# A change to a kernel

A Trainium2 kernel in Tile for eight cores. Each change is traced through the code before it is run; then its result is given, and at the end why.

## The inputs

From the reference program:

~~~python
kernel_name = 'mk_prb_d1_jaxref_r4_728603'
~~~

The reference program's inputs, by name, type and shape, before any split over the cores:

~~~text
L0_attn_x: bfloat16 [16, 1024, 256]
L0_attn_log_A: bfloat16 [256, 32]
L0_attn_B_w: bfloat16 [32, 256]
L0_attn_B_b: bfloat16 [32]
L0_attn_C_w: bfloat16 [32, 256]
L0_attn_C_b: bfloat16 [32]
L0_attn_D_skip: bfloat16 [256]
L0_attn_dt_w: bfloat16 [256, 256]
L0_attn_dt_b: bfloat16 [256]
L0_ffn_wg: bfloat16 [256, 8]
L0_ffn_w1: bfloat16 [8, 256, 1024]
L0_ffn_b1: bfloat16 [8, 1024]
L0_ffn_w2: bfloat16 [8, 1024, 256]
L0_ffn_b2: bfloat16 [8, 256]
~~~

## The kernel

This version passes the check below. Lines that stand in the diff are not repeated here, as marked.

~~~python
import numpy as np
import concourse.bass as bass
import concourse.tile as tile
from concourse import mybir
from concourse.kernels.custom_comms.mesh import tile_mesh_allgather_device
BF = mybir.dt.bfloat16
F32 = mybir.dt.float32
I32 = mybir.dt.int32
U32 = mybir.dt.uint32
ACTF = mybir.ActivationFunctionType
OP = mybir.AluOpType
AX = mybir.AxisListType
NCORE = 8
S = 1024
D = 256
NST = 32
E = 8
H = 1024
NT = 16
CAP = 4096
NSLOT_T = 39
NG = 4
GN = NST // NG
def input_shard_spec():
    return {"L0_attn_x": (("core_a", "core_b", "hbm"), None, None)}
def kernel(tc: tile.TileContext, ins: dict, outs: list) -> None:
    nc = tc.nc
    x = ins["L0_attn_x"]
    out = outs[0]
    groups = [list(range(NCORE))]
    eye = np.eye(128, dtype=np.float32)
    ident_d = nc.inline_tensor(eye, name="c_ident")
    upper_d = nc.inline_tensor(np.triu(np.ones((128, 128), np.float32), 1), name="c_upper")
    sel_d = nc.inline_tensor(
        np.kron(np.eye(8, dtype=np.float32), np.ones((1, 128), np.float32)), name="c_sel"
    )
    iota8_d = nc.inline_tensor(np.arange(8, dtype=np.float32)[None, :], name="c_iota8")
    iotaj_d = nc.inline_tensor(
        np.repeat(np.arange(40, dtype=np.float32), 8)[None, :], name="c_iotaj"
    )
    before_d = nc.inline_tensor(np.tril(np.ones((8, 8), np.float32), -1), name="c_before")
    from contextlib import ExitStack
    with ExitStack() as stk:
# ... lines 44 to 52 stand in the diff
        psY = stk.enter_context(tc.psum_pool(name="psY", bufs=1))
        psM = stk.enter_context(tc.psum_pool(name="psM", bufs=2))
        def mtile(shape, dt=F32):
            return psM.tile(shape, dt, name="m", tag="m")
        nc.scalar.preload_act_table_set("natural_log_exp_and_others")
        x_sb = big.tile([128, NT, D], BF, name="x_sb")
        for s in range(2):
            for q in range(2):
                eng = nc.sync if q == 0 else nc.scalar
                lo = s * 8 + q * 4
                eng.dma_start(
                    out=x_sb[:, lo : lo + 4, :],
                    in_=x[s, q * 512 : (q + 1) * 512, :].rearrange("(i p) d -> p i d", p=128),
                )
        ident = cst.tile([128, 128], BF, name="ident")
# ... lines 68 to 75 stand in the diff
        nc.sync.dma_start(out=iotaj[:], in_=iotaj_d[0:1, :].rearrange("o (j e) -> o j e", e=8))
        pid = nc.sync.partition_id()
        before = cst.tile([128, 8], F32, name="before")
        nc.sync.dma_start(
            out=before[:],
            in_=before_d[bass.ds(pid, 1), :].partition_broadcast(128).rearrange("p o e -> p (o e)"),
        )
        ones = cst.tile([128, 128], BF, name="ones")
        nc.vector.memset(ones[:], 1.0)
        dtw = tmp.tile([128, 2, D], BF, name="dtw", bufs=1)
        nc.scalar.dma_start(out=dtw[:], in_=ins["L0_attn_dt_w"][:, :].rearrange("(k p) d -> p k d", p=128))
        bcw = tmp.tile([64, D], BF, name="bcw", bufs=1)
        nc.scalar.dma_start(out=bcw[0:32, :], in_=ins["L0_attn_B_w"][:, :])
        nc.scalar.dma_start(out=bcw[32:64, :], in_=ins["L0_attn_C_w"][:, :])
        wg = cst.tile([128, 2, E], BF, name="wg")
        nc.sync.dma_start(out=wg[:], in_=ins["L0_ffn_wg"][:, :].rearrange("(k p) e -> p k e", p=128))
        dtb = cst.tile([128, 2], BF, name="dtb")
        nc.sync.dma_start(out=dtb[:], in_=ins["L0_attn_dt_b"][:].rearrange("(k p) -> p k", p=128))
        dsk = cst.tile([128, 2], BF, name="dsk")
        nc.sync.dma_start(out=dsk[:], in_=ins["L0_attn_D_skip"][:].rearrange("(k p) -> p k", p=128))
        cb = cst.tile([32, 1], BF, name="cb")
        nc.sync.dma_start(out=cb[:], in_=ins["L0_attn_C_b"][:].rearrange("(p o) -> p o", o=1))
        bb = cst.tile([128, NST], BF, name="bb")
        nc.sync.dma_start(
            out=bb[:],
            in_=ins["L0_attn_B_b"][:].rearrange("(o n) -> o n", o=1).partition_broadcast(128).rearrange("p o n -> p (o n)"),
        )
        logA = tmp.tile([128, 2, NST], BF, name="logA", bufs=1)
        nc.sync.dma_start(out=logA[:], in_=ins["L0_attn_log_A"][:, :].rearrange("(k p) n -> p k n", p=128))
        negA = cst.tile([128, 2, NST], F32, name="negA")
        nc.scalar.activation(negA[:], logA[:], ACTF.Exp)
        nc.vector.tensor_scalar(negA[:], negA[:], -1.0, None, OP.mult)
        dtb_f = cst.tile([128, 2], F32, name="dtb_f")
        nc.vector.tensor_copy(dtb_f[:], dtb[:])
        cb_f = cst.tile([32, 1], F32, name="cb_f")
        nc.vector.tensor_copy(cb_f[:], cb[:])
        eps = cst.tile([128, 1], F32, name="eps")
        nc.vector.memset(eps[:], 1e-5)
        wT = cst.tile([128, 2, D], BF, name="wT")
        bcT = cst.tile([128, 2, 64], BF, name="bcT")
        pt = mtile([128, 2, D], BF)
        for k in range(2):
            for m in range(2):
                nc.tensor.transpose(pt[:, k, m * 128 : (m + 1) * 128], dtw[:, m, k * 128 : (k + 1) * 128], ident[:])
        nc.scalar.copy(wT[:], pt[:])
        pt = mtile([128, 2, 64], BF)
        for k in range(2):
            nc.tensor.transpose(pt[:, k, :], bcw[:, k * 128 : (k + 1) * 128], ident[0:64, 0:64])
        nc.scalar.copy(bcT[:], pt[:])
        diagD = cst.tile([128, 2, 128], BF, name="diagD")
        dsk_f = cst.tile([128, 2], F32, name="dsk_f")
        nc.vector.tensor_copy(dsk_f[:], dsk[:])
        for k in range(2):
            nc.vector.tensor_scalar(diagD[:, k, :], ident[:], dsk_f[:, k : k + 1], None, OP.mult)
        mv = cst.tile([128, NT, 2], F32, name="mv")
# ... lines 131 to 223 stand in the diff
                out=dg[:],
                in_=b_sb[:, s * 8 : (s + 1) * 8, n : n + 1].to_broadcast([128, 8, 128]),
                pattern=[[0, 8], [1, 128]],
                compare_op=OP.is_equal,
                fill=0.0,
# ... lines 229 to 239 stand in the diff
                    lhsT=wTok[:, s * 8 + j, hf * 128 : (hf + 1) * 128],
                    rhs=dg[:, j, :],
# ... lines 242 to 277 stand in the diff
                    nc.tensor.matmul(
                        pl[:, j, :], lhsT=xT[:, k, j * 128 : (j + 1) * 128], rhs=wg[:, k, :], start=k == 0, stop=k == 1
# ... lines 280 to 428 stand in the diff
            nc.scalar.copy(o[:], p[:])
# ... lines 430 to 493 stand in the diff
~~~

## The check

Each version is built for the chip and then run in the instruction-level simulator with its race detector on. The run must end, and the outputs must be finite and agree with the reference within bounds. A version can fail by a data race, a semaphore race, a deadlock, NaN or inf, wrong values, a read of memory that it has not written, or a refusal by the build. The simulator fills memory that was never written with NaN and refuses most reads of bytes that still belong to an earlier tile. Tile gives a tile its slot at its first write; tiles of one tag take their slots in the order in which the code first writes them, while other ready work may be reordered; a deadlock over slots is found when the kernel is built.

## Change 1, to the kernel above

~~~diff
--- before.py
+++ after.py
@@ -44,9 +44,9 @@
         cst = stk.enter_context(tc.tile_pool(name="cst", bufs=1))
         big = stk.enter_context(tc.tile_pool(name="big", bufs=1))
         tmp = stk.enter_context(tc.tile_pool(name="tmp", bufs=2))
-        rep = stk.enter_context(tc.tile_pool(name="rep", bufs=GN + 4))
+        rep = stk.enter_context(tc.tile_pool(name="rep", bufs=GN + 2))
         lop = stk.enter_context(tc.tile_pool(name="lop", bufs=3))
-        ysp = stk.enter_context(tc.tile_pool(name="ysp", bufs=2 * NG + 2))
+        ysp = stk.enter_context(tc.tile_pool(name="ysp", bufs=2 * NG + 1))
         ffp = stk.enter_context(tc.tile_pool(name="ffp", bufs=2))
         dr = stk.enter_context(tc.tile_pool(name="dr", bufs=1, space=bass.MemoryType.DRAM))
         psU = stk.enter_context(tc.psum_pool(name="psU", bufs=2))
@@ -68,8 +68,9 @@
         nc.gpsimd.dma_start(out=ident[:], in_=ident_d[:, :])
         upper = cst.tile([128, 128], BF, name="upper")
         nc.gpsimd.dma_start(out=upper[:], in_=upper_d[:, :])
-        sel = cst.tile([8, 1024], BF, name="sel")
-        nc.gpsimd.dma_start(out=sel[:], in_=sel_d[:, :])
+        sel = cst.tile([128, 1024], BF, name="sel")
+        nc.vector.memset(sel[:], 0.0)
+        nc.gpsimd.dma_start(out=sel[0:8, :], in_=sel_d[:, :])
         iota8 = cst.tile([128, 8], F32, name="iota8")
         nc.sync.dma_start(out=iota8[:], in_=iota8_d[0:1, :].partition_broadcast(128).rearrange("p o e -> p (o e)"))
         iotaj = cst.tile([1, 40, 8], F32, name="iotaj")
@@ -131,93 +132,97 @@
         rstd = cst.tile([128, NT], F32, name="rstd")
         xn = big.tile([128, NT, D], BF, name="xn")
         xnT = big.tile([128, 2, NT * 128], BF, name="xnT")
-        def layer_norm(s):
-            for i in range(s * 8, s * 8 + 8):
+        def stats(lo, hi):
+            for i in range(lo, hi):
                 st = tmp.tile([128, nc.vector.BN_STATS_DIM], F32, name="bnst", bufs=4)
                 nc.vector.bn_stats(st[:], x_sb[:, i, :])
                 nc.vector.bn_aggr(mv[:, i, :], st[:])
-            sl = slice(s * 8, s * 8 + 8)
             lv = tmp.tile([128, 8], F32, name="lv")
-            nc.scalar.activation(lv[:], mv[:, sl, 1], ACTF.Ln, bias=eps[:])
-            nc.scalar.activation(rstd[:, sl], lv[:], ACTF.Exp, scale=-0.5)
-            for i in range(s * 8, s * 8 + 8):
+            nc.scalar.activation(lv[:, 0 : hi - lo], mv[:, lo:hi, 1], ACTF.Ln, bias=eps[:])
+            nc.scalar.activation(rstd[:, lo:hi], lv[:, 0 : hi - lo], ACTF.Exp, scale=-0.5)
+        def normalise(lo, hi):
+            for i in range(lo, hi):
                 nc.vector.tensor_scalar(
                     xn[:, i, :], x_sb[:, i, :], mv[:, i, 0:1], rstd[:, i : i + 1], OP.subtract, OP.mult
                 )
-            for k in range(2):
-                p = mtile([128, 1024], BF)
-                for j in range(8):
+        def flip(dst, src, lo):
+            p = mtile([128, 2, 512], BF)
+            for k in range(2):
+                for j in range(4):
                     nc.tensor.transpose(
-                        p[:, j * 128 : (j + 1) * 128], xn[:, s * 8 + j, k * 128 : (k + 1) * 128], ident[:]
+                        p[:, k, j * 128 : (j + 1) * 128], src[:, lo + j, k * 128 : (k + 1) * 128], ident[:]
                     )
-                nc.scalar.copy(xnT[:, k, s * 1024 : (s + 1) * 1024], p[:])
+            nc.scalar.copy(dst[:, :, lo * 128 : (lo + 4) * 128], p[:])
         dt = big.tile([128, 2, NT * 128], F32, name="dt")
         wTok = big.tile([128, NT, D], BF, name="wTok")
         b_sb = big.tile([128, NT, NST], BF, name="b_sb")
-        c_dram = dr.tile([2, NST, S], BF, name="c_dram")
-        def project(s):
-            cols = slice(s * 1024, (s + 1) * 1024)
-            for hf in range(2):
-                z = psU.tile([128, 1024], F32, name="z", tag="u")
-                for nb in range(2):
-                    for k in range(2):
-                        nc.tensor.matmul(
-                            z[:, nb * 512 : (nb + 1) * 512],
-                            lhsT=wT[:, k, hf * 128 : (hf + 1) * 128],
-                            rhs=xnT[:, k, s * 1024 + nb * 512 : s * 1024 + (nb + 1) * 512],
-                            start=k == 0,
-                            stop=k == 1,
-                        )
-                a = lop.tile([128, 1024], F32, name="sp_a", tag="abar")
-                nc.scalar.activation(a[:], z[:], ACTF.Abs, bias=dtb_f[:, hf : hf + 1])
-                nc.scalar.activation(a[:], a[:], ACTF.Exp, scale=-1.0)
-                nc.scalar.activation(a[:], a[:], ACTF.Ln, bias=1.0)
-                r = lop.tile([128, 1024], F32, name="sp_r", tag="abar")
+        c_dram = [dr.tile([NST, S], BF, name="c_dram%d" % s) for s in range(2)]
+        def proj_bc(s):
+            pb = mtile([128, 8, NST])
+            for j in range(8):
+                for k in range(2):
+                    nc.tensor.matmul(
+                        pb[:, j, :],
+                        lhsT=xnT[:, k, s * 1024 + j * 128 : s * 1024 + (j + 1) * 128],
+                        rhs=bcT[:, k, 0:32],
+                        start=k == 0,
+                        stop=k == 1,
+                    )
+            nc.vector.tensor_tensor(
+                b_sb[:, s * 8 : (s + 1) * 8, :], pb[:],
+                bb[:].unsqueeze(1).to_broadcast([128, 8, NST]), OP.add,
+            )
+            c_sb = tmp.tile([32, 1024], BF, name="c_sb", bufs=1)
+            for nb in range(2):
+                pc = mtile([32, 512])
+                for k in range(2):
+                    nc.tensor.matmul(
+                        pc[:],
+                        lhsT=bcT[:, k, 32:64],
+                        rhs=xnT[:, k, s * 1024 + nb * 512 : s * 1024 + (nb + 1) * 512],
+                        start=k == 0,
+                        stop=k == 1,
+                    )
+                nc.vector.tensor_scalar(
+                    c_sb[:, nb * 512 : (nb + 1) * 512], pc[:], cb_f[:, 0:1], None, OP.add
+                )
+            nc.sync.dma_start(out=c_dram[s][:, :], in_=c_sb[:])
+        def proj_dt(s, hf, nb):
+            c0 = s * 1024 + nb * 512
+            cols = slice(c0, c0 + 512)
+            z = mtile([128, 512])
+            for k in range(2):
+                nc.tensor.matmul(
+                    z[:], lhsT=wT[:, k, hf * 128 : (hf + 1) * 128], rhs=xnT[:, k, cols], start=k == 0, stop=k == 1
+                )
+            a = tmp.tile([128, 512], F32, name="sp_a")
+            r = tmp.tile([128, 512], F32, name="sp_r")
+            nc.scalar.activation(a[:], z[:], ACTF.Abs, bias=dtb_f[:, hf : hf + 1])
+            if s == 0:
                 nc.vector.tensor_scalar(r[:], z[:], dtb_f[:, hf : hf + 1], 0.0, OP.add, OP.max)
-                eng = nc.vector if s == 0 else nc.gpsimd
-                eng.tensor_tensor(dt[:, hf, cols], r[:], a[:], OP.add)
-                w = lop.tile([128, 1024], BF, name="w", tag="h")
-                eng.tensor_tensor(w[:], dt[:, hf, cols], xnT[:, hf, cols], OP.mult)
-                p = mtile([128, 8, 128], BF)
-                for j in range(8):
-                    nc.tensor.transpose(p[:, j, :], w[:, j * 128 : (j + 1) * 128], ident[:])
-                nc.scalar.copy(wTok[:, s * 8 : (s + 1) * 8, hf * 128 : (hf + 1) * 128], p[:])
-                if hf == 0:
-                    pb = mtile([128, 8, NST])
-                    for j in range(8):
-                        for k in range(2):
-                            nc.tensor.matmul(
-                                pb[:, j, :],
-                                lhsT=xnT[:, k, s * 1024 + j * 128 : s * 1024 + (j + 1) * 128],
-                                rhs=bcT[:, k, 0:32],
-                                start=k == 0,
-                                stop=k == 1,
-                            )
-                    nc.vector.tensor_tensor(
-                        b_sb[:, s * 8 : (s + 1) * 8, :], pb[:],
-                        bb[:].unsqueeze(1).to_broadcast([128, 8, NST]), OP.add,
-                    )
-                    c_sb = tmp.tile([32, 1024], BF, name="c_sb")
-                    for nb in range(2):
-                        pc = mtile([32, 512])
-                        for k in range(2):
-                            nc.tensor.matmul(
-                                pc[:],
-                                lhsT=bcT[:, k, 32:64],
-                                rhs=xnT[:, k, s * 1024 + nb * 512 : s * 1024 + (nb + 1) * 512],
-                                start=k == 0,
-                                stop=k == 1,
-                            )
-                        nc.vector.tensor_scalar(
-                            c_sb[:, nb * 512 : (nb + 1) * 512], pc[:], cb_f[:, 0:1], None, OP.add
-                        )
-                    nc.sync.dma_start(out=c_dram[s, :, :], in_=c_sb[:])
+            else:
+                nc.scalar.activation(r[:], z[:], ACTF.Relu, bias=dtb_f[:, hf : hf + 1])
+            nc.scalar.activation(a[:], a[:], ACTF.Exp, scale=-1.0)
+            nc.scalar.activation(a[:], a[:], ACTF.Ln, bias=1.0)
+            eng = nc.vector if s == 0 else nc.gpsimd
+            eng.tensor_tensor(dt[:, hf, cols], r[:], a[:], OP.add)
+            w = tmp.tile([128, 512], BF, name="w")
+            eng.tensor_tensor(w[:], dt[:, hf, cols], xnT[:, hf, cols], OP.mult)
+            return w
+        def proj_w(s, hf, nb, w):
+            p = mtile([128, 4, 128], BF)
+            for j in range(4):
+                nc.tensor.transpose(p[:, j, :], w[:, j * 128 : (j + 1) * 128], ident[:])
+            lo = s * 8 + nb * 4
+            nc.scalar.copy(wTok[:, lo : lo + 4, hf * 128 : (hf + 1) * 128], p[:])
         y_parts = {}
+        reps = {}
+        cost = {"P": 0.0, "D": 0.0}
         def rep_tiles(s, n):
             cr = rep.tile([128, 1024], BF, name="cr")
             nc.sync.dma_start(
                 out=cr[:],
-                in_=c_dram[s, n : n + 1, :].partition_broadcast(128).rearrange("p o t -> p (o t)"),
+                in_=c_dram[s][n : n + 1, :].partition_broadcast(128).rearrange("p o t -> p (o t)"),
             )
             dg = rep.tile([128, 8, 128], BF, name="dg")
             nc.gpsimd.affine_select(
@@ -229,11 +234,23 @@
                 base=0,
                 channel_multiplier=-1,
             )
-            return cr, dg
-        def unit(s, hf, n, cr, dg, y, first, last, on_dve):
-            ab = lop.tile([128, 1024], F32, name="ab", tag="abar")
-            nc.scalar.activation(ab[:], dt[:, hf, s * 1024 : (s + 1) * 1024], ACTF.Exp, scale=negA[:, hf, n : n + 1])
+            cost["P"] += 1.05
+            reps[s, n] = cr, dg
+        units = [
+            (s, g, hf, g * GN + q)
+            for s in range(2) for g in range(NG) for hf in range(2) for q in range(GN)
+        ]
+        NU = len(units)
+        ab, uu, hh, hcs, ys_ps = {}, {}, {}, {}, {}
+        def emit_a(i):
+            s, g, hf, n = units[i]
+            t = lop.tile([128, 1024], F32, name="ab", tag="abar", bufs=4)
+            nc.scalar.activation(t[:], dt[:, hf, s * 1024 : (s + 1) * 1024], ACTF.Exp, scale=negA[:, hf, n : n + 1])
+            ab[i] = t
+        def emit_u(i):
+            s, g, hf, n = units[i]
             u = psU.tile([128, 1024], F32, name="u", tag="u")
+            dg = reps[s, n][1]
             for j in range(8):
                 nc.tensor.matmul(
                     u[:, j * 128 : (j + 1) * 128],
@@ -242,36 +259,54 @@
                     start=True,
                     stop=True,
                 )
-            h = lop.tile([128, 1024], BF, name="h", tag="h")
-            nc.vector.tensor_tensor_scan(h[:], ab[:], u[:], 0.0, OP.mult, OP.add)
-            hc = lop.tile([128, 1024], BF, name="hc", tag="hc")
-            (nc.vector if on_dve else nc.gpsimd).tensor_tensor(hc[:], h[:], cr[:], OP.mult)
+            uu[i] = u
+        def emit_s(i):
+            h = lop.tile([128, 1024], BF, name="h", tag="h", bufs=4)
+            nc.vector.tensor_tensor_scan(h[:], ab.pop(i)[:], uu.pop(i)[:], 0.0, OP.mult, OP.add)
+            hh[i] = h
+            cost["D"] += 2.19
+        def emit_h(i, eng):
+            s, g, hf, n = units[i]
+            hc = lop.tile([128, 1024], BF, name="hc", tag="hc", bufs=4)
+            eng.tensor_tensor(hc[:], hh.pop(i)[:], reps[s, n][0][:], OP.mult)
+            hcs[i] = hc
+        def emit_n(i):
+            s, g, hf, n = units[i]
+            q = n - g * GN
+            if q == 0:
+                ys_ps[0] = [psY.tile([128, 512], F32, name="y%d" % nb) for nb in range(2)]
+            hc = hcs.pop(i)
             for nb in range(2):
                 nc.tensor.matmul(
-                    y[:, nb * 512 : (nb + 1) * 512], lhsT=ident[:], rhs=hc[:, nb * 512 : (nb + 1) * 512],
-                    start=first, stop=last,
-                )
+                    ys_ps[0][nb][:], lhsT=ident[:], rhs=hc[:, nb * 512 : (nb + 1) * 512],
+                    start=q == 0, stop=q == GN - 1,
+                )
+            if q == GN - 1:
+                ys = ysp.tile([128, 1024], BF, name="ys")
+                for nb in range(2):
+                    nc.scalar.copy(ys[:, nb * 512 : (nb + 1) * 512], ys_ps[0][nb][:])
+                y_parts[s, hf, g] = ys
         gate = cst.tile([128, NT, 2], F32, name="gate")
         slot = cst.tile([128, NT, 2], I32, name="slot")
         te = cst.tile([1, 40], I32, name="te")
         xd = dr.tile([40 * 128, D], BF, name="xd")
         od = dr.tile([40 * 128, D], BF, name="od")
-        def router():
+        R = {}
+        sh = [128, NT, E]
+        sh4 = [128, NT, 2, E]
+        def r_tile(name, shape, dt_=F32):
+            R[name] = tmp.tile(shape, dt_, name="r_" + name, bufs=1)
+            return R[name]
+        def router_0():
             zero = ffp.tile([128, 1024], BF, name="zero", tag="hT")
-            nc.vector.memset(zero[:], 0.0)
+            nc.gpsimd.memset(zero[:], 0.0)
             nc.sync.dma_start(
                 out=xd[:, :].rearrange("(a p b) d -> p a (b d)", p=128, b=4),
                 in_=zero[:].unsqueeze(1).to_broadcast([128, 10, 1024]),
             )
-            xT = tmp.tile([128, 2, NT * 128], BF, name="xT", bufs=1)
-            for s in range(2):
-                for k in range(2):
-                    p = mtile([128, 1024], BF)
-                    for j in range(8):
-                        nc.tensor.transpose(
-                            p[:, j * 128 : (j + 1) * 128], x_sb[:, s * 8 + j, k * 128 : (k + 1) * 128], ident[:]
-                        )
-                    nc.scalar.copy(xT[:, k, s * 1024 : (s + 1) * 1024], p[:])
+            R["xT"] = big.tile([128, 2, NT * 128], BF, name="xT", tag="xT")
+        def router_1():
+            xT = R["xT"]
             pl = mtile([128, NT + 1, E])
             for j in range(NT):
                 for k in range(2):
@@ -280,149 +315,179 @@
                     )
             for k in range(2):
                 nc.tensor.matmul(pl[:, NT, :], lhsT=ones[:], rhs=wg[:, k, :], start=k == 0, stop=k == 1)
-            cs = tmp.tile([128, E], F32, name="cs")
+            cs = r_tile("cs", [128, E])
             nc.vector.tensor_copy(cs[:], pl[:, NT, :])
-            lg = tmp.tile([128, NT, E], F32, name="lg", bufs=1)
-            t1 = tmp.tile([128, NT, E], F32, name="t1", bufs=1)
-            sh = [128, NT, E]
+            lg = r_tile("lg", sh)
+            t1 = r_tile("t1", sh)
             nc.vector.tensor_tensor(
                 t1[:], mv[:, :, 0:1].to_broadcast(sh), cs[:].unsqueeze(1).to_broadcast(sh), OP.mult
             )
             nc.vector.tensor_tensor(lg[:], pl[:, 0:NT, :], t1[:], OP.subtract)
             nc.vector.tensor_tensor(lg[:], lg[:], rstd[:].unsqueeze(2).to_broadcast(sh), OP.mult)
-            mx = tmp.tile([128, NT, 8], F32, name="mx", bufs=1)
-            ix = tmp.tile([128, NT, 8], U32, name="ix", bufs=1)
-            for j in range(NT):
-                nc.vector.max(mx[:, j, :], lg[:, j, :])
-                nc.vector.max_index(ix[:, j, :], mx[:, j, :], lg[:, j, :])
-            ed = tmp.tile([128, NT], F32, name="ed", bufs=1)
+            r_tile("mx", [128, NT, 8])
+            r_tile("ix", [128, NT, 8], U32)
+            cost["D"] += 0.9
+        def router_2(lo):
+            for j in range(lo, lo + 8):
+                nc.vector.max(R["mx"][:, j, :], R["lg"][:, j, :])
+            for j in range(lo, lo + 8):
+                nc.vector.max_index(R["ix"][:, j, :], R["mx"][:, j, :], R["lg"][:, j, :])
+            cost["D"] += 1.25
+        def router_3():
+            mx, ix = R["mx"], R["ix"]
+            ed = r_tile("ed", [128, NT])
             nc.vector.tensor_tensor(ed[:], mx[:, :, 1], mx[:, :, 0], OP.subtract)
             nc.scalar.activation(ed[:], ed[:], ACTF.Exp)
-            den = tmp.tile([128, NT], F32, name="den", bufs=1)
-            nc.vector.tensor_scalar(den[:], ed[:], 1.0, None, OP.add)
-            nc.vector.reciprocal(den[:], den[:])
-            ixf = tmp.tile([128, NT, 2], F32, name="ixf", bufs=1)
+            ixf = r_tile("ixf", [128, NT, 2])
             nc.vector.tensor_copy(ixf[:], ix[:, :, 0:2])
-            mask = tmp.tile([128, NT, 2, E], BF, name="mask", bufs=1)
+            mask = r_tile("mask", sh4, BF)
             for k in range(2):
                 nc.vector.tensor_tensor(
                     mask[:, :, k, :], iota8[:].unsqueeze(1).to_broadcast(sh),
                     ixf[:, :, k : k + 1].to_broadcast(sh), OP.is_equal,
                 )
+            den = r_tile("den", [128, NT])
+            nc.vector.tensor_scalar(den[:], ed[:], 1.0, None, OP.add)
+            nc.vector.reciprocal(den[:], den[:])
             pp = mtile([128, 2, NT, 2 * E])
+            R["pp"] = pp
             mflat = mask[:].rearrange("p i k e -> p (i k e)")
             nc.tensor.matmul(pp[:, 0, :, :].rearrange("p i c -> p (i c)"), lhsT=upper[:], rhs=mflat, start=True, stop=True)
             nc.tensor.matmul(pp[:, 1, :, :].rearrange("p i c -> p (i c)"), lhsT=ones[:], rhs=mflat, start=True, stop=True)
-            tot = tmp.tile([128, NT, 2 * E], F32, name="tot", bufs=1)
-            nc.vector.tensor_copy(tot[:], pp[:, 1, :, :])
+            tot = r_tile("tot", [128, NT, 2 * E])
+            pre = r_tile("pre", sh4)
+            nc.scalar.copy(tot[:], pp[:, 1, :, :])
+            nc.scalar.copy(pre[:].rearrange("p i k e -> p i (k e)"), pp[:, 0, :, :])
+            cost["D"] += 1.0
+        def router_4():
+            tot, pre = R["tot"], R["pre"]
             cum = tot
             for lv, stp in enumerate((1, 2, 4, 8)):
-                nx = tmp.tile([128, NT, 2 * E], F32, name="cum%d" % (lv % 2), bufs=1)
+                nx = tmp.tile([128, NT, 2 * E], F32, name="cum%d" % (lv % 2), tag="cum%d" % (lv % 2), bufs=1)
                 nc.vector.tensor_copy(nx[:, 0:stp, :], cum[:, 0:stp, :])
                 nc.vector.tensor_tensor(nx[:, stp:, :], cum[:, stp:, :], cum[:, : NT - stp, :], OP.add)
                 cum = nx
-            grand = tmp.tile([128, 2, E], F32, name="grand", bufs=1)
+            grand = r_tile("grand", [128, 2, E])
             nc.vector.tensor_copy(grand[:], cum[:, NT - 1, :].rearrange("p (k e) -> p k e", k=2))
-            pre = tmp.tile([128, NT, 2, E], F32, name="pre", bufs=1)
             pref = pre[:].rearrange("p i k e -> p i (k e)")
-            nc.vector.tensor_tensor(pref, cum[:], tot[:], OP.subtract)
-            nc.vector.tensor_tensor(pref, pp[:, 0, :, :], pref, OP.add)
-            every = tmp.tile([128, 8, 2 * E], F32, name="every", bufs=1)
+            nc.vector.tensor_tensor(pref, pref, cum[:], OP.add)
+            nc.vector.tensor_tensor(pref, pref, tot[:], OP.subtract)
+            every = r_tile("every", [128, 8, 2 * E])
             tile_mesh_allgather_device(
                 tc, every[:], grand[:].rearrange("p k e -> p (k e)"), "R p f -> S p R f", replica_groups=groups
             )
-            ne = tmp.tile([128, E], F32, name="ne", bufs=1)
+            cost["D"] += 2.3
+        def router_5():
+            grand, pre, mask = R["grand"], R["pre"], R["mask"]
+            ne = r_tile("ne", [128, E])
             nc.vector.tensor_tensor(ne[:], grand[:, 0, :], grand[:, 1, :], OP.add)
             nc.vector.tensor_scalar(ne[:], ne[:], 127.0, None, OP.add)
-            nti = tmp.tile([128, E], I32, name="nti", bufs=1)
+            nti = r_tile("nti", [128, E], I32)
             nc.vector.tensor_copy(nti[:], ne[:])
             nc.vector.tensor_single_scalar(nti[:], nti[:], 7, OP.arith_shift_right)
-            ntf = tmp.tile([128, E], F32, name="ntf", bufs=1)
+            ntf = r_tile("ntf", [128, E])
             nc.vector.tensor_copy(ntf[:], nti[:])
-            one8 = tmp.tile([128, E], F32, name="one8", bufs=1)
+            one8 = r_tile("one8", [128, E])
             nc.vector.memset(one8[:], 1.0)
-            inc = tmp.tile([128, E], F32, name="inc", bufs=1)
+            inc = r_tile("inc", [128, E])
             nc.vector.tensor_tensor_scan(inc[:], one8[:], ntf[:], 0.0, OP.mult, OP.add)
-            off = tmp.tile([128, 2, E], F32, name="off", bufs=1)
+            off = r_tile("off", [128, 2, E])
             nc.vector.tensor_tensor(off[:, 0, :], inc[:], ntf[:], OP.subtract)
             nc.vector.tensor_scalar(off[:, 0, :], off[:, 0, :], 128.0, None, OP.mult)
             nc.vector.tensor_tensor(off[:, 1, :], off[:, 0, :], grand[:, 0, :], OP.add)
-            sh4 = [128, NT, 2, E]
-            t2 = tmp.tile([128, NT, 2, E], F32, name="t2", bufs=1)
+            t2 = tmp.tile(sh4, F32, name="t2", tag="cum0", bufs=1)
             nc.vector.tensor_tensor(t2[:], pre[:], off[:].unsqueeze(1).to_broadcast(sh4), OP.add)
             nc.vector.tensor_tensor(t2[:], t2[:], mask[:], OP.mult)
-            slf = tmp.tile([128, NT, 2], F32, name="slf", bufs=1)
+            slf = r_tile("slf", [128, NT, 2])
             nc.vector.tensor_reduce(slf[:], t2[:], axis=AX.X, op=OP.add)
             nc.vector.tensor_copy(slot[:], slf[:])
-            tge = tmp.tile([1, 40, 8], F32, name="tge", bufs=1)
+            tge = r_tile("tge", [1, 40, 8])
             nc.vector.tensor_tensor(tge[:], iotaj[:], inc[0:1, :].unsqueeze(1).to_broadcast([1, 40, 8]), OP.is_ge)
-            tef = tmp.tile([1, 40], F32, name="tef", bufs=1)
+            tef = r_tile("tef", [1, 40])
             nc.vector.tensor_reduce(tef[:], tge[:], axis=AX.X, op=OP.add)
             nc.vector.tensor_scalar(tef[:], tef[:], 7.0, None, OP.min)
             nc.vector.tensor_copy(te[:], tef[:])
-            for j in range(NT):
-                for k in range(2):
-                    nc.gpsimd.indirect_dma_start(
-                        out=xd[:, :],
-                        out_offset=bass.IndirectOffsetOnAxis(ap=slot[:, j, k : k + 1].bitcast(U32), axis=0),
-                        in_=xn[:, j, :],
-                        in_offset=None,
-                    )
-            tv = tmp.tile([128, 8, 2 * E], F32, name="tv", bufs=1)
+            cost["D"] += 3.0
+        def scatter(j):
+            for k in range(2):
+                nc.gpsimd.indirect_dma_start(
+                    out=xd[:, :],
+                    out_offset=bass.IndirectOffsetOnAxis(ap=slot[:, j, k : k + 1].bitcast(U32), axis=0),
+                    in_=xn[:, j, :],
+                    in_offset=None,
+                )
+            cost["P"] += 1.95
+        def router_6():
+            every, pre, mask, ed, den = (R[k] for k in ("every", "pre", "mask", "ed", "den"))
+            tv = r_tile("tv", [128, 8, 2 * E])
             nc.vector.tensor_tensor(tv[:], every[:], before[:].unsqueeze(2).to_broadcast([128, 8, 2 * E]), OP.mult)
-            gp = tmp.tile([128, 2, E], F32, name="gp", bufs=1)
+            gp = r_tile("gp", [128, 2, E])
             nc.vector.tensor_reduce(
                 gp[:].rearrange("p k e -> p (k e)"), tv[:].rearrange("p r c -> p c r"), axis=AX.X, op=OP.add
             )
-            all0 = tmp.tile([128, E], F32, name="all0", bufs=1)
+            all0 = r_tile("all0", [128, E])
             nc.vector.tensor_reduce(all0[:], every[:, :, 0:E].rearrange("p r e -> p e r"), axis=AX.X, op=OP.add)
             nc.vector.tensor_tensor(gp[:, 1, :], gp[:, 1, :], all0[:], OP.add)
             nc.vector.tensor_tensor(pre[:], pre[:], gp[:].unsqueeze(1).to_broadcast(sh4), OP.add)
             nc.vector.tensor_tensor(pre[:], pre[:], mask[:], OP.mult)
-            loc = tmp.tile([128, NT, 2], F32, name="loc", bufs=1)
+            loc = r_tile("loc", [128, NT, 2])
             nc.vector.tensor_reduce(loc[:], pre[:], axis=AX.X, op=OP.add)
             nc.vector.tensor_scalar(loc[:], loc[:], float(CAP), None, OP.is_lt)
             nc.vector.tensor_tensor(gate[:, :, 0], den[:], loc[:, :, 0], OP.mult)
             nc.vector.tensor_tensor(ed[:], ed[:], den[:], OP.mult)
             nc.vector.tensor_tensor(gate[:, :, 1], ed[:], loc[:, :, 1], OP.mult)
+            cost["D"] += 1.8
         w1, b1, w2, b2 = (ins["L0_ffn_" + k] for k in ("w1", "b1", "w2", "b2"))
-        def ffn_tile(j):
+        bias_t = [cst.tile([128, 128 + D], BF, name="bias%d" % k) for k in range(2)]
+        for t in bias_t:
+            nc.vector.memset(t[:], 0.0)
+        row0 = cst.tile([128, 128], BF, name="row0")
+        nc.vector.memset(row0[:], 0.0)
+        nc.vector.memset(row0[0:1, :], 1.0)
+        F = {}
+        def ffn_load(j):
             ev = nc.sync.value_load(te[0:1, j : j + 1], min_val=0, max_val=7)
             w1s = ffp.tile([128, 2, H], BF, name="w1s")
             nc.sync.dma_start(out=w1s[:], in_=w1[bass.ds(ev, 1), :, :].rearrange("o (k p) h -> p (o k) h", p=128))
             w2s = ffp.tile([128, 8, D], BF, name="w2s")
             nc.sync.dma_start(out=w2s[:], in_=w2[bass.ds(ev, 1), :, :].rearrange("o (k p) d -> p (o k) d", p=128))
-            b1s = ffp.tile([8, 128], BF, name="b1s")
-            nc.sync.dma_start(out=b1s[:], in_=b1[bass.ds(ev, 1), :].rearrange("o (k p) -> (o k) p", p=128))
-            b2s = ffp.tile([1, D], BF, name="b2s")
-            nc.sync.dma_start(out=b2s[:], in_=b2[bass.ds(ev, 1), :])
+            bs = bias_t[j % 2]
+            nc.sync.dma_start(out=bs[0:8, 0:128], in_=b1[bass.ds(ev, 1), :].rearrange("o (k p) -> (o k) p", p=128))
+            nc.sync.dma_start(out=bs[0:1, 128:], in_=b2[bass.ds(ev, 1), :])
             xg = ffp.tile([128, D], BF, name="xg")
             nc.sync.dma_start(out=xg[:], in_=xd[j * 128 : (j + 1) * 128, :])
+            F[j] = [w1s, w2s, bs, xg]
+        def ffn_flip(j):
+            xg = F[j][3]
             p = mtile([128, 2, 128], BF)
             for k in range(2):
                 nc.tensor.transpose(p[:, k, :], xg[:, k * 128 : (k + 1) * 128], ident[:])
             xgT = ffp.tile([128, 2, 128], BF, name="xgT")
             nc.scalar.copy(xgT[:], p[:])
             hT = ffp.tile([128, 8, 128], BF, name="hT")
-            for q in range(2):
-                p = mtile([128, 4, 128])
-                nc.tensor.matmul(
-                    p[:].rearrange("p a b -> p (a b)"), lhsT=b1s[:], rhs=sel[:, q * 512 : (q + 1) * 512],
-                    start=True, stop=False, skip_group_check=True,
-                )
-                for c in range(4):
-                    for k in range(2):
-                        nc.tensor.matmul(
-                            p[:, c, :],
-                            lhsT=w1s[:, k, (q * 4 + c) * 128 : (q * 4 + c + 1) * 128],
-                            rhs=xgT[:, k, :],
-                            start=False,
-                            stop=k == 1 and c == 3,
-                            skip_group_check=True,
-                        )
-                nc.scalar.activation(hT[:, q * 4 : (q + 1) * 4, :], p[:], ACTF.Relu)
+            F[j] += [xgT, hT]
+        def ffn_up(j, q):
+            w1s, w2s, bs, xg, xgT, hT = F[j]
+            p = mtile([128, 4, 128])
+            nc.tensor.matmul(
+                p[:].rearrange("p a b -> p (a b)"), lhsT=bs[:, 0:128], rhs=sel[:, q * 512 : (q + 1) * 512],
+                start=True, stop=False, skip_group_check=True,
+            )
+            for c in range(4):
+                for k in range(2):
+                    nc.tensor.matmul(
+                        p[:, c, :],
+                        lhsT=w1s[:, k, (q * 4 + c) * 128 : (q * 4 + c + 1) * 128],
+                        rhs=xgT[:, k, :],
+                        start=False,
+                        stop=k == 1 and c == 3,
+                        skip_group_check=True,
+                    )
+            nc.scalar.activation(hT[:, q * 4 : (q + 1) * 4, :], p[:], ACTF.Relu)
+        def ffn_down(j):
+            w1s, w2s, bs, xg, xgT, hT = F.pop(j)
             p = mtile([128, D])
-            nc.tensor.matmul(p[:], lhsT=ones[0:1, :], rhs=b2s[:], start=True, stop=False)
+            nc.tensor.matmul(p[:], lhsT=row0[:], rhs=bs[:, 128:], start=True, stop=False)
             for c in range(8):
                 nc.tensor.matmul(p[:], lhsT=hT[:, c, :], rhs=w2s[:, c, :], start=False, stop=c == 7)
             o = ffp.tile([128, D], BF, name="o_sb")
@@ -430,64 +495,179 @@
             nc.sync.dma_start(out=od[j * 128 : (j + 1) * 128, :], in_=o[:])
         mine = [dr.tile([S, D], BF, name="mine%d" % s) for s in range(2)]
         every_out = [dr.tile([NCORE, S, D], BF, name="every_out%d" % s) for s in range(2)]
-        def finish(s):
-            of = ffp.tile([128, 8, D], BF, name="of", bufs=1)
-            for j in range(8):
-                i = s * 8 + j
-                p = mtile([128, D])
-                nc.tensor.matmul(p[:], lhsT=ident[:], rhs=x_sb[:, i, :], start=True, stop=False, skip_group_check=True)
-                for hf in range(2):
+        of = {}
+        gath = {}
+        def gather(i):
+            for k in range(2):
+                go = ffp.tile([128, D], BF, name="go", bufs=6)
+                nc.gpsimd.indirect_dma_start(
+                    out=go[:],
+                    out_offset=None,
+                    in_=od[:, :],
+                    in_offset=bass.IndirectOffsetOnAxis(ap=slot[:, i, k : k + 1].bitcast(U32), axis=0),
+                )
+                dgt = ffp.tile([128, 128], BF, name="dgt", bufs=6)
+                nc.scalar.activation(dgt[:], ident[:], ACTF.Copy, scale=gate[:, i, k : k + 1])
+                gath[i, k] = go, dgt
+            cost["P"] += 1.95
+        def stem(i):
+            s, j = divmod(i, 8)
+            if s not in of:
+                if not of:
+                    both = big.tile([128, 2, 8, D], BF, name="both", tag="xT")
+                    of[0], of[1] = both[:, 0, :, :], both[:, 1, :, :]
+            gs = range(NG) if s == 0 else range(NG - 1)
+            p = mtile([128, D])
+            nc.tensor.matmul(p[:], lhsT=ident[:], rhs=x_sb[:, i, :], start=True, stop=False, skip_group_check=True)
+            for hf in range(2):
+                nc.tensor.matmul(
+                    p[:, hf * 128 : (hf + 1) * 128], lhsT=xnT[:, hf, i * 128 : (i + 1) * 128], rhs=diagD[:, hf, :],
+                    start=False, stop=False, skip_group_check=True,
+                )
+            for hf in range(2):
+                for g in gs:
                     nc.tensor.matmul(
-                        p[:, hf * 128 : (hf + 1) * 128], lhsT=xnT[:, hf, i * 128 : (i + 1) * 128], rhs=diagD[:, hf, :],
-                        start=False, stop=False, skip_group_check=True,
+                        p[:, hf * 128 : (hf + 1) * 128],
+                        lhsT=y_parts[s, hf, g][:, j * 128 : (j + 1) * 128],
+                        rhs=ident[:],
+                        start=False, stop=hf == 1 and g == gs[-1], skip_group_check=True,
                     )
-                for k in range(2):
-                    go = ffp.tile([128, D], BF, name="go", bufs=4)
-                    nc.gpsimd.indirect_dma_start(
-                        out=go[:],
-                        out_offset=None,
-                        in_=od[:, :],
-                        in_offset=bass.IndirectOffsetOnAxis(ap=slot[:, i, k : k + 1].bitcast(U32), axis=0),
-                    )
-                    dgt = ffp.tile([128, 128], BF, name="dgt", bufs=4)
-                    nc.scalar.activation(dgt[:], ident[:], ACTF.Copy, scale=gate[:, i, k : k + 1])
-                    nc.tensor.matmul(p[:], lhsT=dgt[:], rhs=go[:], start=False, stop=False, skip_group_check=True)
-                for hf in range(2):
-                    for g in range(NG):
-                        nc.tensor.matmul(
-                            p[:, hf * 128 : (hf + 1) * 128],
-                            lhsT=y_parts[s, hf, g][:, j * 128 : (j + 1) * 128],
-                            rhs=ident[:],
-                            start=False, stop=hf == 1 and g == NG - 1, skip_group_check=True,
-                        )
-                nc.scalar.copy(of[:, j, :], p[:])
-            nc.sync.dma_start(out=mine[s][:, :].rearrange("(j p) d -> p j d", p=128), in_=of[:])
+            nc.scalar.copy(of[s][:, j, :], p[:])
+        def experts(i):
+            s, j = divmod(i, 8)
+            p = mtile([128, D])
+            nc.tensor.matmul(p[:], lhsT=ident[:], rhs=of[s][:, j, :], start=True, stop=False, skip_group_check=True)
+            for k in range(2):
+                go, dgt = gath.pop((i, k))
+                nc.tensor.matmul(p[:], lhsT=dgt[:], rhs=go[:], start=False, stop=k == 1, skip_group_check=True)
+            nc.scalar.copy(of[s][:, j, :], p[:])
+        def total_last(j, g):
+            p = mtile([128, D])
+            nc.tensor.matmul(p[:], lhsT=ident[:], rhs=of[1][:, j, :], start=True, stop=False, skip_group_check=True)
+            for hf in range(2):
+                nc.tensor.matmul(
+                    p[:, hf * 128 : (hf + 1) * 128],
+                    lhsT=y_parts[1, hf, g][:, j * 128 : (j + 1) * 128],
+                    rhs=ident[:],
+                    start=False, stop=hf == 1, skip_group_check=True,
+                )
+            nc.scalar.copy(of[1][:, j, :], p[:])
+        def send(s):
+            nc.sync.dma_start(out=mine[s][:, :].rearrange("(j p) d -> p j d", p=128), in_=of[s])
             tile_mesh_allgather_device(tc, every_out[s][:, :, :], mine[s][:, :], replica_groups=groups)
             nc.sync.dma_start(
                 out=out[:, :, :].rearrange("(r s) t d -> s r t d", s=2)[s],
                 in_=every_out[s][:, :, :],
             )
-        layer_norm(0)
-        project(0)
-        layer_norm(1)
-        project(1)
-        work = [router] + [lambda j=j: ffn_tile(j) for j in range(NSLOT_T)]
-        done0 = False
-        count = 0
-        for s in range(2):
-            for g in range(NG):
-                reps = {n: rep_tiles(s, n) for n in range(g * GN, (g + 1) * GN)}
-                for hf in range(2):
-                    y = psY.tile([128, 1024], F32, name="y")
-                    for q, n in enumerate(range(g * GN, (g + 1) * GN)):
-                        unit(s, hf, n, *reps[n], y, q == 0, q == GN - 1, count % 5 == 4)
-                        count += 1
-                        if count >= 4 and count % 2 == 0 and work:
-                            work.pop(0)()
-                        elif not work and s == 1 and not done0:
-                            done0 = True
-                            finish(0)
-                    ys = ysp.tile([128, 1024], BF, name="ys")
-                    nc.scalar.copy(ys[:], y[:])
-                    y_parts[s, hf, g] = ys
-        finish(1)
+        ET = mybir.EngineType
+        todo = {}
+        def at(i, fn, *args):
+            todo.setdefault(i, []).append((fn, args))
+        F0 = 24
+        for lo in (8, 12):
+            at(1 if lo == 8 else 2, flip, xnT, xn, lo)
+        at(0, router_0)
+        for q in range(4):
+            at(1 + q, lambda q=q: flip(R["xT"], x_sb, q * 4))
+        at(5, router_1)
+        at(6, router_2, 0)
+        at(7, router_2, 8)
+        at(8, router_3)
+        at(9, router_4)
+        at(11, router_5)
+        for j in range(NT):
+            at(12 + j // 2, scatter, j)
+        at(14, router_6)
+        ws = {}
+        steps = 20
+        for hf in range(2):
+            for nb in range(2):
+                def dt1(hf=hf, nb=nb):
+                    ws[hf, nb] = proj_dt(1, hf, nb)
+                    cost["P"] += 2.5
+                at(steps, dt1)
+                at(steps + 2, lambda hf=hf, nb=nb: proj_w(1, hf, nb, ws.pop((hf, nb))))
+                steps += 4
+        at(40, proj_bc, 1)
+        for j in range(NSLOT_T):
+            f = F0 + 2 * j
+            at(f - 2, ffn_load, j)
+            at(f - 1, ffn_flip, j)
+            at(f, ffn_up, j, 0)
+            at(f, ffn_up, j, 1)
+            at(f + 1, ffn_down, j)
+        G0 = F0 + 2 * NSLOT_T + 2
+        for j in range(NT):
+            at(G0 + j, gather, j)
+            at(67 + j if j < 8 else 114 + (j - 8) // 2, stem, j)
+            at(G0 + j + 2, experts, j)
+        at(G0 + 10, send, 0)
+        with tc.manual_schedule(engines={ET.PE, ET.Activation, ET.DVE, ET.Pool}):
+            stats(0, 4)
+            stats(4, 8)
+            normalise(0, 4)
+            flip(xnT, xn, 0)
+            normalise(4, 8)
+            flip(xnT, xn, 4)
+            w00 = proj_dt(0, 0, 0)
+            w01 = proj_dt(0, 0, 1)
+            proj_bc(0)
+            proj_w(0, 0, 0, w00)
+            proj_w(0, 0, 1, w01)
+            rep_tiles(0, 0)
+            rep_tiles(0, 1)
+            emit_a(0)
+            emit_a(1)
+            emit_u(0)
+            emit_u(1)
+            stats(8, 16)
+            emit_a(2)
+            w10 = proj_dt(0, 1, 0)
+            w11 = proj_dt(0, 1, 1)
+            proj_w(0, 1, 0, w10)
+            proj_w(0, 1, 1, w11)
+            for n in range(2, GN):
+                rep_tiles(0, n)
+            cost["P"] = cost["D"] = 0.0
+            late = []
+            lag = []
+            for i in range(NU):
+                s, g, hf, n = units[i]
+                emit_s(i)
+                for fn in late:
+                    fn()
+                late = []
+                if cost["P"] + 2.08 <= cost["D"] + 1.0:
+                    emit_h(i, nc.gpsimd)
+                    cost["P"] += 2.08
+                else:
+                    late.append(lambda i=i: emit_h(i, nc.vector))
+                    cost["D"] += 0.61
+                if i == 1:
+                    normalise(8, 16)
+                if i + 3 < NU:
+                    emit_a(i + 3)
+                if i >= 2:
+                    emit_n(i - 2)
+                if i + 2 < NU:
+                    emit_u(i + 2)
+                q = i % (2 * GN)
+                nxt = i // (2 * GN) + 1
+                if nxt < 2 * NG:
+                    s2, g2 = divmod(nxt, NG)
+                    if 5 <= q < 7:
+                        rep_tiles(s2, g2 * GN + q - 5)
+                    elif 9 <= q < 15:
+                        rep_tiles(s2, g2 * GN + q - 7)
+                for fn, args in todo.pop(i, []):
+                    fn(*args)
+            for fn in late:
+                fn()
+            emit_n(NU - 2)
+            emit_n(NU - 1)
+            for i in sorted(todo):
+                for fn, args in todo[i]:
+                    fn(*args)
+            for j in range(8):
+                total_last(j, NG - 1)
+            send(1)
~~~

### Trace

1. Inventory, in diff order.
 - Pools: `rep` goes to GN+2 and `ysp` to 2*NG+1. `sel` becomes 128 rows, zeroed first.
 - `layer_norm` becomes `stats`, `normalise` and `flip`. `project` becomes `proj_bc`, `proj_dt` and `proj_w`, using tags "m", sp_a, sp_r and w. `c_dram` becomes two DRAM tiles.
 - `unit` becomes `emit_a/u/s/h/n`, with `abar`, `h` and `hc` at bufs=4. psY holds y0 and y1, one bank each.
 - `router` becomes `router_0..6` plus `scatter`. xT moves to `big` and shares tag "xT" with `both`; t2 takes tag cum0.
 - FFN is split into four functions, with fixed `bias_t` tiles and `row0`.
 - `finish` becomes `gather`, `stem`, `experts`, `total_last` and `send`.
 - The driver runs a step table under `tc.manual_schedule` for PE, Activation, DVE and Pool.

2. Constants: GN = 32//4 = 8, so NU = 2*4*2*8 = 128 units, `rep` has 10 slots and `ysp` 9. A unit's index is 64s+16g+8hf+q.

3. SBUF bytes per partition, each tile padded to 32.
 - cst: 8928, with `bias_t` 1536 and `row0` 256.
 - big: five of 8192, dt 16384, b_sb 1024; 58368.
 - tmp: 14144 for weights, statistics and projection, plus 10048 for the router; 24192.
 - rep: 10*4096 = 40960. lop: 16384+8192+8192 = 32768. ysp: 9*2048 = 18432.
 - ffp: 4096+8192+8192+1024+1024+1024+3072+1536 = 28160.
 - Sum 211808. The Trainium skill gives 224 KiB active less 16 KiB of descriptor scratch, about 208 KiB. It fits with about 1,000 bytes to spare. The all-gather helper's own space is not printed.

4. PSUM: `psU` takes 2 slots of 2 banks, `psY` two tiles of one bank, `psM` two slots of at most 2 KiB (`[128, 2, 512]` BF, `[128, 512]` F32 and pp are each 2048). That is 4+2+2 = 8 banks, exactly full.

5. Does in-order issue on four engines deadlock over slots? It could if a tile's first write came, in code order, before the last read of the tile whose slot it needs.
 - `abar`: 0, 1, 2 are written before the loop. Trip i reads ab[i], then `emit_a(i + 3)` writes; three are live, of 4.
 - `u`: `emit_s(i)` frees one before `emit_u(i + 2)`; two live, of 2.
 - `h`: at most two live. `hc`: `emit_h(i)` runs in trip i or, through `late`, in trip i+1; `emit_n(i)` runs in trip i+2, so at most three are live.
 - y0/y1: the q==7 copies to `ys` precede the next q==0 matmul in code.

6. Do ten `rep` slots hold? Tiles 0..7 come before the loop and 8, 9 at trips 5, 6. Tile 10 comes at trip 9 and needs tile 0, last read by `emit_h(8)`. That runs in trip 8, or after `emit_s(9)`, in either case before the `rep_tiles` line of trip 9. Tile 15 at trip 14 needs tile 5, read by unit 13. Tile 18 at trip 25 needs tile 8, unit 24. The pattern repeats. As for availability, `emit_u(16)` is in trip 14 and its tile came at trip 5; `emit_u(23)` is in trip 21 and its tile came at 14.

7. `ysp`: s=0 parts are written at trips 9, 17, ..., 65; s=1 parts at 73, 81, ..., 121 and after the loop. The ninth takes the spare slot. The tenth, at 81, needs a freed s=0 part; stems 0..7 run at 67..74. The s=1 stems run at 114..117 with `range(NG - 1)`; the g=2, hf=1 part is written at 113. Part g=3 is left to `total_last`, after the loop. No read precedes its write.

8. Are s=1 inputs ready? `normalise(8, 16)` is in trip 1 ahead of `flip(xnT, xn, 8)`, and rstd comes from `stats(8, 16)` before the loop. `dt1` runs at 20, 24, 28, 32 and `proj_w` two trips later each. `proj_bc(1)` is at 40. First uses are `rep_tiles(1, 0)` at 53, `emit_a(64)` at 61 and `emit_u(64)` at 62. For s=1 the `r` tile comes from ScalarE `Relu`, so Pool reads only SBUF operands.

9. Router names: `router_0` sets R["xT"] at trip 0; flips at 1..4 fill columns 0..2047; `router_1` reads at 5. lg, mx, ix, mask, ed, den, pre, tot, grand and every are each made by `r_tile` in an earlier stage. `pre` is now pp[:,0] + cum - tot, the same integer sum. Slot "cum0": t2's predecessor is the lv=2 tile, last read at lv=3 in `router_4`. `both` takes xT's slot at trip 67, long after trip 5. These all close.

10. FFN: load j at 22+2j, flip 23+2j, up 24+2j, down 25+2j. `bias_t[j % 2]` is rewritten at 22+2j; its previous readers end at 21+2j, and Tile orders that WAR. Could the widened K=128 matmul read unwritten rows? `nc.vector.memset(t[:], 0.0)` and the `sel` memset cover rows 8..127. For b2, `row0` selects partition 0 and rows 1..7 of columns 128: stay zero. The arithmetic is unchanged. `zero` on tag hT is used first and released once its DMA is done.

11. Tail: scatters at 12..19 precede load 0 at 22. The last down is at 101 and the first gather at 104. `experts(i)` comes two trips after `gather(i)` and is registered before `gather(i+2)` at the same trip, so four `go` tiles are live, of 6. At trip 114 the order is stem 8, experts 8, stem 9, gather 10, send 0; experts 0..7 ran at 106..113. Every scheduled step is at most 121, so nothing is left for the final loop to reorder.

12. Values: the output is rounded to bf16 once more per stage through `of`. That adds at most two roundings beyond the former one, small next to bf16 inputs. Each `p` group starts with a matmul over all 256 columns with start=True and later ones accumulate, so the bits are set as needed.

13. Weighing: no slot wait points to a later instruction and no read precedes its writer. The riskiest new access is the `cr`/`dg` rotation with ten slots, closed by `for fn in late: fn()` running ahead of `rep_tiles` in each trip. What remains open is the all-gather helper inside the manual order and the roughly 1,000 spare bytes; the helper's body is unseen. A pass is expected.

Verdict before the run: it passes the check (chance of passing: 80 in 100).

### Result

The version passed the check.

## Why change 1 passed

A near version read memory that it had not written, or went out of bounds:

~~~text
concourse.bass_interp.WorkerFailure: Worker process crashed during simulation: 1 (exit code 1), 2 (exit code 1), 3 (exit code 1), 4 (exit code 1), 5 (exit code 1), 6 (exit code 1), 7 (exit code 1), 8 (exit code 1)
Worker 1 raised RuntimeError: Attempt to read data for sbuf tensor both_3510 (id: 553) accessed memory that's potentially conflicting with
- xT_478 (line 307, id: 98)
(The other workers' errors are in this exception's `raised`, and on stderr.)
~~~

From that version to this one:

~~~diff
--- before.py
+++ after.py
@@ -600,6 +600,6 @@
         for j in range(NT):
             at(G0 + j, gather, j)
+            at(67 + j if j < 8 else 114 + (j - 8) // 2, stem, j)
             at(G0 + j + 2, experts, j)
-            at(67 + j if j < 8 else 115 + (j - 8) // 2, stem, j)
         at(G0 + 10, send, 0)
         with tc.manual_schedule(engines={ET.PE, ET.Activation, ET.DVE, ET.Pool}):
~~~

The tightest place is the order of `stem` and `experts` for the second half. `experts(i)` reads `of[s][:, j, :]`, which `stem(i)` writes through `nc.scalar.copy(of[s][:, j, :], p[:])`. With G0 = 104, `experts` 8, 9, 10 fall at trips 114, 115, 116. The kernel puts `stem` 8 and 9 at 114 and 10 at 115, and registers `stem` before `experts` in the same loop pass. So at 114, `stem` 8 precedes `experts` 8; all later ones come an entire trip or more ahead.

The near version used `115 + (j - 8) // 2` and registered `stem` last. `experts(8)` then ran at 114, a trip before `stem(8)`. `experts` 9 and 10 shared trips 115 and 116 with their stems but were registered first. `both` takes `xT`'s slot through tag "xT" and its first write, `stem(0)`, so unwritten parts of it still hold `xT`. The message names `both_3510` against `xT_478` but not the reading instruction. In the near version's table only `experts` 8, 9 and 10 read a slice of `both` before its stem writes it, and the `of[s][:, j, :]` matmul of `experts(8)` comes first.

The rule, from the check as stated and the message: the simulator refuses most reads of bytes that still belong to an earlier tile, a matmul's read of `of` among them. The other bound is trip 113: `emit_n(111)` writes the g=2, hf=1 part there, ahead of that trip's table entries, so `stem(8)` may run at the end of 113 or in 114 ahead of `experts(8)`.

On a chip. No chip run of this version is shown, and a pass in the simulator leaves that open.

The trace in hindsight. The forecast was right. Step 11 decided it: "stem 8, experts 8, stem 9" is the order at trip 114, and the near version breaks exactly that order. Step 7 supplies the other bound, the part written at 113. The recounts agree: 211808 bytes, 8 banks, loop steps at most 121. Step 13 names the `cr`/`dg` rotation as the riskiest access; the near version shows the `stem`/`experts` pair was the tight one, and step 11 had closed it. The pass settles, for this check, the open doubt on the spare bytes and on the unseen all-gather helper inside the manual order.

To carry over. Where a manual step table splits a stage into producer and consumer entries, compute both trips for the first indices of each half and, where they tie, the registration order. Where a reused tag hides stale bytes, check each sub-slice is written before it is read.
